# A change to a kernel

A Trainium2 kernel in raw Bass. Each change is traced through the code before it is run; then its result is given, and at the end why.

## The kernel

This version passes the check below. Parts that the changes do not touch are left out, as marked.

~~~python
from contextlib import ExitStack
import concourse.bass as bass
from concourse import mybir
P = 128
F = 128
J = 4
GE = P * J
W = 64
U = 4
GB = 8
R = 8
LAG = 2
DEN = 32
# ... lines 14 to 17 left out
Q = 4
# ... lines 19 to 23 left out
HEADS = 4
HD = F // HEADS
ED = 64
BASES = 4
# ... lines 28 to 38 left out
class Link:
    def __init__(self, eng, sem, base=0):
        self.eng, self.sem, self.base, self.n = eng, sem, base, 0
    def __call__(self, ins, wait=True):
        self.n += 1
        ins.then_inc(self.sem, 1)
        if wait:
            self.eng.wait_ge(self.sem, self.base + self.n)
class Shapes:
    def __init__(self, n_nodes, n_edges):
        self.N, self.E = n_nodes, n_edges
        self.NT = -(-n_nodes // P)
        self.NP = self.NT * P
        self.NTP = -(-self.NT // Q) * Q
# ... lines 53 to 74 left out
def bcast(ap, axis, n):
    ap = ap.unsqueeze(axis)
    shape = list(ap.shape)
    shape[axis] = n
    return ap.broadcast_to(shape)
def norm_constants(link, v, stats, mean, var, tmp):
    link(v.tensor_tensor(mean[:, :], stats[:, :, 1], stats[:, :, 4], ALU.add), False)
    link(v.tensor_tensor(tmp[:, :], stats[:, :, 1], stats[:, :, 4], ALU.subtract), False)
    link(v.tensor_tensor(var[:, :], stats[:, :, 2], stats[:, :, 5], ALU.add))
    link(v.tensor_scalar(mean[:, :], mean[:, :], 0.5, None, ALU.mult), False)
    link(v.scalar_tensor_tensor(tmp[:, :], tmp[:, :], 0.25, tmp[:, :], ALU.mult, ALU.mult), False)
    link(v.tensor_scalar(var[:, :], var[:, :], 1.0 / F, EPS, ALU.mult, ALU.add))
    link(v.tensor_tensor(var[:, :], var[:, :], tmp[:, :], ALU.add))
def setup_phase(nc, S, a, t):
    NB, NGP, NT, N, TR = S.NB, S.NGP, S.NT, S.N, S.NR // P
# ... lines 90 to 92 left out
    CHUNKS = 4
    cuts = [full_n * q // CHUNKS for q in range(CHUNKS + 1)]
    ends = cuts[:CHUNKS] + [TR]
    with ExitStack() as c:
        sb = lambda n, s, d=F32: c.enter_context(nc.sbuf_tensor(f"setup_{n}", s, d))
        sem = lambda n: c.enter_context(nc.semaphore(n))
# ... lines 99 to 114 left out
        base = sb("base", [P, NB])
# ... lines 116 to 122 left out
        loaded, consts = sem("loaded"), sem("setup_consts")
        step, found, spread = sem("setup_step"), sem("found"), sem("setup_spread")
        taken, stored = sem("taken"), sem("rows_stored")
        xs, stats = sb("xs", [P, TR, F]), sb("n0_stats", [P, NT, 6])
        mean, var, tmp = sb("n0_mean", [P, NT]), sb("n0_var", [P, NT]), sb("n0_tmp", [P, NT])
# ... lines 128 to 138 left out
        w_loaded, w_turned, w_taken, w_step, w_by_head = (sem(f"w_{n}") for n in ("loaded", "turned", "taken", "step", "by_head_made"))
# ... lines 140 to 152 left out
        for j in range(J):
            own = slice(DEN * j, DEN * j + T9)
# ... lines 155 to 291 left out
            link(v.tensor_copy(t["base"][0:1, 0:NB * P], ps_base[0:1, 0:NB * P]))
# ... lines 293 to 324 left out
            link(v.tensor_tensor(spot[:, :], t["ident"][:, :], t["attn"][:, :], ALU.mult))
            v.tensor_reduce(by_head[:, :], spot[:, :].rearrange("p (h d) -> p h d", d=HD), AX_X, ALU.add).then_inc(w_by_head, 1)
            v.wait_ge(w_by_head, 1)
            v.tensor_tensor(spot[:, :], t["proj_b"][:, 0:F], t["attn"][:, :], ALU.mult).then_inc(w_by_head, 1)
            v.wait_ge(w_by_head, 2)
            v.tensor_reduce(t["proj_b"][:, F:F + HEADS], spot[:, :].rearrange("p (h d) -> p h d", d=HD), AX_X, ALU.add).then_inc(w_by_head, 1)
# ... lines 331 to 340 left out
            link(v.tensor_copy(t["node_wT"][:, F:F + HEADS], ps_head[:, 0:HEADS]), False)
# ... lines 342 to 401 left out
def pipelined(eng, S, t, stages, in_order=None, after=None):
# ... lines 403 to 431 left out
def with_nodes(eng, S, t, stages, nodes, in_order=None, after=None, at_cut=None):
# ... lines 433 to 464 left out
    with eng.Else():
# ... lines 466 to 482 left out
        ends = max(bodies, S.PAIRS + LAG + at_most // GB) if nodes else bodies
# ... lines 484 to 488 left out
def wide_only(eng, S, t, before, in_order, after=None):
# ... lines 490 to 502 left out
def narrow_only(eng, S, t, before, stages, nodes=(), after=None):
# ... lines 504 to 508 left out
    ends = max(turns, -(-(S.PAIRS + LAG + at_most // GB) // per_body)) if nodes else turns
# ... lines 510 to 548 left out
def bin_hot(v, t, out, g, w, columns):
    own, columns = bcast(t["hi"][:, ds(g * J, J)], 2, columns.shape[1]), bcast(columns, 1, J)
# ... lines 551 to 553 left out
def tiles_of(table, at, n):
    return table.rearrange("(n p) f -> p n f", p=P)[:, ds(at, n), :]
def sum_gru_phase(nc, S, t):
    NGP, NR, PAIRS = S.NGP, S.NR, S.PAIRS
    both = t["big"]
    HI = S.NT
    with ExitStack() as c:
        sb = lambda n, s, d=F32: c.enter_context(nc.sbuf_tensor(f"L0_{n}", s, d))
        sem = lambda n: c.enter_context(nc.semaphore(f"L0_{n}"))
        ps = lambda n, s=[P, 512]: c.enter_context(nc.psum_tensor(f"L0_{n}", s, F32))
# ... lines 564 to 582 left out
        msgT, hT = sb("msgT", [P, 2 * P]), sb("hT", [P, 2 * P])
        gates, rz, cand, n_out = sb("gates", [P, 2, 4 * F]), sb("rz", [P, 2, 2 * F]), sb("cand", [P, 2, F]), sb("n_out", [P, 2, F])
        x1, h1 = sb("x1", [P, 2, F]), sb("h1", [P, 2, F])
        stats, mean, var, tmp, deg = sb("stats", [P, 2, 6]), sb("mean", [P, 2]), sb("var", [P, 2]), sb("tmp", [P, 2]), sb("deg", [P, 2])
        ps_msg, ps_h, ps_g, ps_columns = ps("ps_msg"), ps("ps_h"), ps("ps_g", [P, 2, 512]), ps("ps_columns")
        h_in, b_in, x_out, h_out = sem("h_in"), sem("b_in"), sem("x_out"), sem("h_out")
        turned, messaged, gated = sem("turned"), sem("messaged"), sem("gated")
        staged, copied, acted = sem("staged"), sem("copied"), sem("acted")
        dv = sem("dv")
        CA, C, PADS = 6, 21, NR // P - 2 * PAIRS
        block = c.enter_context(nc.Block())
        @block.sync
        def _(sp):
# ... lines 596 to 629 left out
            def store_x(m, groups):
                sp.wait_ge(dv, m * C + C + 10)
                sp.nop(nofuse=True)
                sp.dma_start(tiles_of(t["X1"], m * 2, 2), x1[:, :, :]).then_inc(x_out, 16)
# ... lines 634 to 655 left out
        def _(act):
# ... lines 657 to 664 left out
            def copy_turned(m, groups):
                act.wait_ge(turned, m + 2)
                act.wait_ge(gated, m + 1)
                act.activation(hT[:, :], ps_h[:, 0:2 * P], ACT.Copy).then_inc(copied, 1)
# ... lines 669 to 681 left out
            def normed(m, groups):
                act.wait_ge(dv, m * C + 2 * C)
                act.wait_ge(h_out, (m + PADS) * 16)
                for k in range(2):
                    act.activation(h1[:, k, :], x1[:, k, :], ACT.Relu, bias=mean[:, k:k + 1], scale=var[:, k:k + 1]).then_inc(acted, 1)
# ... lines 687 to 689 left out
        def _(v):
# ... lines 691 to 718 left out
            def add_bias(m, groups):
                link = Link(v, dv, m * C + C)
                v.wait_ge(gated, m + 2)
                link(v.tensor_tensor(gates[:, :, :], ps_g[:, :, :], bcast(t["gate_b"][:, :], 1, 2), ALU.add))
                link(v.tensor_scalar(deg[:, :], ps_h[:, 2 * P:2 * P + 2], 1.0, None, ALU.add))
            def candidate(m, groups):
                link = Link(v, dv, m * C + C + 2)
                v.wait_ge(acted, m * CA + 1)
                link(v.tensor_tensor(cand[:, :, :], rz[:, :, 0:F], gates[:, :, 3 * F:4 * F], ALU.mult))
                link(v.tensor_tensor(cand[:, :, :], cand[:, :, :], gates[:, :, 2 * F:3 * F], ALU.add))
            def mix(m, groups):
                link = Link(v, dv, m * C + C + 4)
                v.wait_ge(acted, m * CA + 2)
# ... lines 732 to 743 left out
            def scales(m, groups):
                link = Link(v, dv, m * C + C + 17)
                v.wait_ge(acted, m * CA + 4)
# ... lines 747 to 756 left out
        def _(pe):
# ... lines 758 to 781 left out
            def turn(m, groups):
                pe.wait_ge(h_in, m * 16 + 16)
                pe.wait_ge(copied, m * 2 + 2)
                pe.wait_ge(dv, m * C + 2)
                for k in range(2):
                    mm = pe.transpose(ps_h[:, k * P:(k + 1) * P], h_a[:, k, :], t["ident"][:, :])
                mm.then_inc(turned, 1)
# ... lines 789 to 819 left out
def sum_gcn_phase(nc, S, t):
    NGP, NT, NR, PAIRS = S.NGP, S.NT, S.NR, S.PAIRS
    acc = t["big"]
    with ExitStack() as c:
        sb = lambda n, s, d=F32: c.enter_context(nc.sbuf_tensor(f"L1_{n}", s, d))
        sem = lambda n: c.enter_context(nc.semaphore(f"L1_{n}"))
        ps = lambda n: c.enter_context(nc.psum_tensor(f"L1_{n}", [P, 512], F32))
# ... lines 827 to 829 left out
        HI, NU = S.NT, max(S.SETS) * BQ
        before, past, every = sb("before", [P, P], BF16), sb("past", [P, P], BF16), sb("every", [P, P], BF16)
        lower, upto = sb("lower", [P, P]), sb("upto", [P, P])
        units, units_i, firsts, ends = sb("units", [P, S.CHUNKS]), sb("units_i", [P, S.CHUNKS], I32), sb("firsts", [P, S.CHUNKS, P]), sb("ends", [P, S.CHUNKS])
# ... lines 834 to 844 left out
        consts, prep, hot, coeffed, copied, dv = (sem(n) for n in ("consts", "prep", "hot", "coeffed", "copied", "dv"))
# ... lines 846 to 849 left out
        hT, prod, zeros = sb("hT", [P, 2 * P]), sb("prod", [P, 2, BASES * F]), sb("zeros", [P, 1, BASES * F])
        stats, mean, var, tmp, deg = sb("stats", [P, 2, 6]), sb("mean", [P, 2]), sb("var", [P, 2]), sb("tmp", [P, 2]), sb("deg", [P, NT])
        ps_a, ps_h2, ps_b = ps("ps_a"), ps("ps_h2"), ps("ps_b")
        h_in, x_out, hb_out, degrees = sem("h_in"), sem("x_out"), sem("hb_out"), sem("degrees")
        mixed, based, rooted, finished, node_dv = (sem(n) for n in ("mixed", "based", "rooted", "finished", "node_dv"))
        C, CF, PADS = 30, 5, NR // P - 2 * PAIRS
        block = c.enter_context(nc.Block())
        @block.sync
        def _(sp):
            sp.wait_ge(degrees, 2)
            for q in range(PADS):
                sp.dma_start(tiles_of(t["HB"], 2 * PAIRS + q, 1), zeros[:, :, :]).then_inc(hb_out, 16)
                sp.dma_start(tiles_of(t["X2"], 2 * PAIRS + q, 1), zeros[:, :, 0:F]).then_inc(x_out, 16)
            def load_ids(i, r, w, s):
                if s % IB == 0:
# ... lines 865 to 867 left out
                    sp.dma_start(types[:, k, :, :], bcast(t["rows"][ds(i * GB + s, IB), IDS - 1, :], 0, T50)).then_inc(ids_in[k], 16)
# ... lines 869 to 892 left out
        def _(act):
# ... lines 894 to 896 left out
            act.activation(deg[:, :], deg[:, :], ACT.Sqrt).then_inc(degrees, 1)
            act.sem_inc(finished, CF)
            def give_indices(i, r, w, s):
                act.wait_ge(multiplied, r * GB + s + 1)
                act.activation(slot[:, s % R, :], t["src_i"][:, ds((i * GB + s) * J, J)], ACT.Copy).then_inc(idx_ready, 1)
            def store_coefficients(i, r, w, s):
# ... lines 903 to 906 left out
                act.activation(coef[:, k, s % IB, :], ps_coef[0:3 * BASES, :], ACT.Copy).then_inc(copied, 1)
# ... lines 908 to 911 left out
            def root_first(m, groups):
                act.wait_ge(node_dv, m * C + C + 12)
                act.activation(var[:, :], var[:, :], ACT.Sqrt).then_inc(rooted, 1)
            def root_second(m, groups):
                act.wait_ge(node_dv, m * C + C + 27)
                act.activation(var[:, :], var[:, :], ACT.Sqrt).then_inc(rooted, 1)
            def normed(m, groups):
                act.wait_ge(node_dv, m * C + 2 * C)
                act.wait_ge(based, m * 3 + 1)
                for k in range(2):
                    act.activation(h2[:, k, :], x2[:, k, :], ACT.Relu, bias=mean[:, k:k + 1], scale=var[:, k:k + 1]).then_inc(finished, 1)
            def copy_turned(m, groups):
                act.wait_ge(based, m * 3 + 4)
                act.activation(hT[:, :], ps_h2[:, 0:2 * P], ACT.Copy).then_inc(finished, 1)
            def copy_first(m, groups):
                act.wait_ge(based, m * 3 + 5)
                act.wait_ge(hb_out, (m + PADS) * 16)
                act.activation(prod[:, 0, :], ps_b[:, :], ACT.Copy).then_inc(finished, 1)
            def copy_second(m, groups):
                act.wait_ge(based, m * 3 + 6)
                act.activation(prod[:, 1, :], ps_b[:, :], ACT.Copy).then_inc(finished, 1)
            def load_nodes(m, groups):
                act.wait_ge(node_dv, m * C + 20)
                act.dma_start(h_n[:, :, :], tiles_of(t["H1"], m * 2, 2)).then_inc(h_in, 16)
                act.dma_start(x_n[:, :, :], tiles_of(t["X1"], m * 2, 2)).then_inc(h_in, 16)
            def store_x(m, groups):
                act.wait_ge(node_dv, m * C + C + 18)
                act.dma_start(tiles_of(t["X2"], m * 2, 2), x2[:, :, :]).then_inc(x_out, 16)
            def store_products(m, groups):
                act.wait_ge(finished, m * CF + 2 * CF)
                act.dma_start(tiles_of(t["HB"], m * 2, 2), prod[:, :, :]).then_inc(hb_out, 16)
# ... lines 943 to 951 left out
        def _(v):
            v.memset(zeros[:, :, :], 0.0).then_inc(degrees, 1)
            v.memset(t["dinv_src"][:, :], 0.0).then_inc(degrees, 1)
# ... lines 955 to 981 left out
            v.reciprocal(deg[:, :], deg[:, :]).then_inc(degrees, 1)
            v.wait_ge(degrees, 5)
            v.scalar_tensor_tensor(t["dinv_src"][:, 0:NT], t["deg_src"][:, :], 0.5, deg[:, :], ALU.is_gt, ALU.mult).then_inc(degrees, 1)
# ... lines 985 to 988 left out
            for k in range(S.CHUNKS):
                own = slice(S.FIRST_UNIT[k], S.FIRST_UNIT[k] + NU)
                v.tensor_scalar(reached[0:HI, :], unit_row[0:HI, :], ends[0:HI, k:k + 1], None, ALU.is_ge).then_inc(planned, 1)
# ... lines 992 to 1031 left out
            def scale(m, groups):
                link = Link(v, node_dv, m * C + C + 1)
                v.wait_ge(mixed, m * 2 + 2)
                v.wait_ge(x_out, (m + PADS) * 16)
                v.wait_ge(finished, m * CF + 2)
                for k in range(2):
                    link(v.scalar_tensor_tensor(x2[:, k, :], ps_a[:, 2 * P + k * F:2 * P + (k + 1) * F], t["dinv_in"][:, ds(m * 2 + k, 1)],
                                                t["gcn_b"][:, :], ALU.mult, ALU.add), k == 1)
                for k in range(2):
                    link(v.bn_stats(stats[:, k:k + 1, :], x2[:, k:k + 1, :]), k == 1)
                norm_constants(link, v, stats, mean, var, tmp)
            def norm(m, groups):
                link = Link(v, node_dv, m * C + C + 12)
                v.wait_ge(rooted, m * 2 + 1)
                v.wait_ge(h_in, m * 32 + 32)
                link(v.reciprocal(var[:, :], var[:, :]))
                for k in range(2):
                    link(v.tensor_scalar(x2[:, k, :], x2[:, k, :], mean[:, k:k + 1], var[:, k:k + 1], ALU.subtract, ALU.mult), k == 1)
                link(v.tensor_tensor(x2[:, :, :], x2[:, :, :], bcast(t["gcn_gamma"][:, :], 1, 2), ALU.mult))
                link(v.tensor_tensor(x2[:, :, :], x2[:, :, :], bcast(t["gcn_beta"][:, :], 1, 2), ALU.add))
                link(v.tensor_tensor(x2[:, :, :], x2[:, :, :], x_n[:, :, :], ALU.add))
                for k in range(2):
                    link(v.bn_stats(stats[:, k:k + 1, :], x2[:, k:k + 1, :]), k == 1)
            def spread_second(m, groups):
                norm_constants(Link(v, node_dv, m * C + C + 20), v, stats, mean, var, tmp)
            def scales(m, groups):
                link = Link(v, node_dv, m * C + C + 27)
                v.wait_ge(rooted, m * 2 + 2)
                link(v.reciprocal(var[:, :], var[:, :]))
                link(v.tensor_tensor(var[:, :], var[:, :], t["dinv_src"][:, ds(m * 2, 2)], ALU.mult))
                link(v.scalar_tensor_tensor(mean[:, :], mean[:, :], -1.0, var[:, :], ALU.mult, ALU.mult), False)
            with_nodes(v, S, t, [(3, make_hots), (1, find_bins), (0, find_ranks), (0, add)],
                       [(1, add_own), (3, scale), (5, norm), (6, spread_second), (8, scales)],
# ... lines 1065 to 1067 left out
            link(v.scalar_tensor_tensor(place_off[:, :].rearrange("p (g j) -> p g j", j=J), t["hi"][:, last:].rearrange("p (g j) -> p g j", j=J),
                                        float(HI) - 0.5, bcast(trash[:, :], 1, NGP - S.CUTS[-2] * GB), ALU.is_gt, ALU.mult), False)
# ... lines 1070 to 1073 left out
        def _(pe):
# ... lines 1075 to 1079 left out
            pe.matmul(ps_b[0:HI, 0:S.CHUNKS], upto[0:HI, 0:HI], units[0:HI, :], start=True, stop=True).then_inc(planned, 1)
# ... lines 1081 to 1084 left out
            def begin_chunk(k, groups):
                if groups:
                    pe.wait_ge(ranked, groups)
                pe.matmul(seen, firsts[0:HI, k, :], bcast(lower[0:HI, 0:HI], 1, J), start=True, stop=False, skip_group_check=True)
            def rank_within(i, r, w, s):
# ... lines 1090 to 1092 left out
                for j in range(J - 1):
                    mm = pe.matmul(seen[:, j + 1:J, :], every[:, :], bcast(bins[:, k, j, :], 1, J - 1 - j),
                                   start=False, stop=False, skip_group_check=True)
                mm.then_inc(within, 1)
            def rank_past(i, r, w, s):
# ... lines 1098 to 1100 left out
                for j in range(1, J):
                    pe.matmul(seen[:, 0:j, :], every[:, :], bcast(bins[:, k, j, :], 1, j),
# ... lines 1103 to 1108 left out
                pe.matmul(ps_coef[0:3 * BASES, :], t["relation"][0:T50, :], type_hot[:, s % 2, :], start=True, stop=True).then_inc(coeffed, 1)
            def multiply(i, r, w, s):
                n, k = r * GB + s, s % R
                pe.wait_ge(made, n + 1)
                pe.wait_ge(added, n + 2)
                pe.wait_ge(gathered[k], r * (16 * J) + 16 * J)
                for j in range(J):
                    mm = pe.matmul(ps_sum[s % 2][:, 0:W], rows[:, k, j, :], onehot[:, s % U, j, :], start=(j == 0), stop=(j == J - 1))
                mm.then_inc(multiplied, 1)
            def turn(m, groups):
                pe.wait_ge(h_in, m * 32 + 32)
                pe.wait_ge(node_dv, m * C + 3)
                for k in range(2):
                    mm = pe.transpose(ps_a[:, k * P:(k + 1) * P], h_n[:, k, :], t["ident"][:, :])
                mm.then_inc(mixed, 1)
            def mix(m, groups):
                pe.wait_ge(node_dv, m * C + C + 1)
                for k in range(2):
                    mm = pe.matmul(ps_a[:, 2 * P + k * F:2 * P + (k + 1) * F], aggs[:, k * P:(k + 1) * P], t["gcn_wT"][:, :], start=True, stop=True)
                mm.then_inc(mixed, 1)
            def turn_normed(m, groups):
                pe.wait_ge(finished, m * CF + CF + 2)
                for k in range(2):
                    mm = pe.transpose(ps_h2[:, k * P:(k + 1) * P], h2[:, k, :], t["ident"][:, :])
                mm.then_inc(based, 1)
            def base_first(m, groups):
                pe.wait_ge(finished, m * CF + CF + 3)
                pe.matmul(ps_b[:, :], hT[:, 0:P], t["bases"][:, :], start=True, stop=True).then_inc(based, 1)
            def base_second(m, groups):
                pe.wait_ge(finished, m * CF + CF + 4)
                pe.matmul(ps_b[:, :], hT[:, P:2 * P], t["bases"][:, :], start=True, stop=True).then_inc(based, 1)
# ... lines 1140 to 1242 stand in the diff
    first = cuts[1] + 2
    inner = sum(S.SETS[:-1])
    starts = [first + sum(S.SETS[:k]) for k in range(S.CHUNKS)]
    assert starts[-1] < turns and all(cuts[k + 1] + 2 <= starts[k] for k in range(S.CHUNKS - 1))
    wide = eng.value_load(t["wide"][0:1, 0:1], min_val=0, max_val=1)
    def step(i, s, at=None, skip=False):
        for ahead, stage in stages:
            n = s + ahead
            if not isinstance(i, int) or 0 <= i * U + n < turns * U:
                stage(i + n // U, i + n // U, None, n % U)
        if at is not None:
            for q in range(BQ * s // U, BQ * (s + 1) // U):
                block_step(at, q, skip=skip)
    def block_step(at, q, done=False, skip=False):
        for behind, block in blocks:
            if (not done or behind > 0) and not (skip and q < behind):
                block(at + (q - behind) // BQ, (q - behind) % BQ)
    def finish(at):
        for behind, block in blocks:
            for q in range(-behind, 0):
                block(at - 1, q % BQ)
    def rows_of(lo, hi):
        for q in range(BQ):
            block_step(lo, q, skip=True)
        with eng.Fori(lo + 1, hi) as i:
            for q in range(BQ):
                block_step(i, q)
        finish(hi)
    with eng.If(wide > 0):
        with eng.Fori(0, turns) as i:
# ... lines 1273 to 1278 left out
        if blocks:
            t["widely"][0] = True
            rows_of(0, sum(S.SETS))
            t["widely"][0] = False
    with eng.Else():
        for s in range(-max(ahead for ahead, _ in stages), 0):
            step(0, s)
        with eng.Fori(0, first) as i:
# ... lines 1287 to 1290 left out
        if blocks:
            for s in range(U):
                step(first, s, 0, True)
            with eng.Fori(first + 1, starts[1]) as i:
                for s in range(U):
                    step(i, s, i - first)
            for k in range(1, S.CHUNKS - 1):
                if after is not None:
                    after(cuts[k + 1], k + 1)
                with eng.Fori(starts[k], starts[k + 1]) as i:
                    for s in range(U):
                        step(i, s, i - first)
            finish(inner)
        else:
            with eng.Fori(first, starts[-1]) as i:
# ... lines 1306 to 1312 left out
        if blocks:
            rows_of(inner, sum(S.SETS))
def relation_phase(nc, S, t):
    NGP, R2, R4, R3 = S.NGP, 2, 4, 3
    ROWS, NB = IDS + 3 * BASES, sum(S.SETS) * BQ
    real = S.NG
    acc = t["big"]
    with ExitStack() as c:
        sb = lambda n, s, d=F32: c.enter_context(nc.sbuf_tensor(f"msg_{n}", s, d))
        sem = lambda n: c.enter_context(nc.semaphore(f"msg_{n}"))
        ps = lambda n, s: c.enter_context(nc.psum_tensor(f"msg_{n}", s, F32))
# ... lines 1324 to 1332 left out
        ps_dst, ps_c = ps("ps_dst", [P, 512]), ps("ps_c", [P, 2, 512])
        ps_msg = [ps(f"ps_msg{k}", [P, 512]) for k in range(R2)]
        ps_sum, ps_columns = [ps(f"ps_sum{k}", [P, 512]) for k in range(R2)], ps("ps_columns", [P, 512])
        loaded, landed = [sem(f"loaded{k}") for k in range(R4)], [sem(f"landed{k}") for k in range(R4)]
# ... lines 1337 to 1343 left out
        def _(sp):
            def load(i, r, w, s):
                n, g = r * U + s, i * U + s
                sp.wait_ge(spread, n + 1)
                sp.dma_start(rows[:, s, :], t["rows"][ds(g, 1), :, :].rearrange("a m e -> (a m) e")).then_inc(loaded[s], 16)
                at = window_start(sp, S, t, g, w)
                sp.wait_ge(mixed, n + 1)
                sp.nop(nofuse=True)
                sp.dma_start(hb[:, s, :, :].rearrange("p q f -> p (q f)"),
                             t["HB"][ds(at, W), :].rearrange("n (c f) -> (n c) f", c=2)).then_inc(loaded[s], 16)
            def chunk_landed(turns, k):
                skipped = NGP - real if k == S.CHUNKS else 0
                for q in range(R4):
                    sp.wait_ge(landed[q], (turns - (q >= U - skipped)) * (16 * J) + 16 * J)
            def return_rows(i, q):
                if q % 2 == 0:
# ... lines 1360 to 1362 left out
                    sp.dma_start(back[:, q // 2, :, :], tiles_of(t["sorted"], b * 4, 8)).then_inc(returned[q // 2], 16)
            with_blocks(sp, S, t, [(0, load)], [(0, return_rows)], after=chunk_landed)
        @block.gpsimd
        def _(pool):
            for k in range(R4):
                for j in range(J):
                    pool.dma_start(out[:, k, j, :], t["HB"][0:P, 0:WR]).then_inc(landed[k], 16)
            def scatter(i, r, w, s):
                if w is None and isinstance(i, int) and i * U + s >= real:
                    return
                if w is not None:
                    pool.wait_ge(landed[s - 1], r * (16 * J) + (16 * J) * (1 + (s > 0)))
                    pool.nop(nofuse=True)
                for j in range(J):
                    pool.wait_ge(out_copied, r * U + s + 1 + R4)
                    pool.nop(nofuse=True)
                    pool.indirect_dma_start(t["sorted"], bass.IndirectOffsetOnAxis(ap=idx[:, s, j:j + 1], axis=0),
                                            out[:, s, j, :], None, **({} if w is None else {"compute_op": ALU.add})).then_inc(landed[s], 16)
            with_blocks(pool, S, t, [(0, scatter)], [])
        @block.scalar
        def _(act):
            act.sem_inc(dst_copied, 1)
            act.sem_inc(out_copied, R4)
            def copy_dst(i, r, w, s):
# ... lines 1387 to 1389 left out
                act.activation(dst_sp[:, s % R2, :, :], by_tile(ps_dst[:, :]), ACT.Copy).then_inc(dst_copied, 1)
            def copy_out(i, r, w, s):
                n, g = r * U + s, i * U + s
                act.wait_ge(landed[s], r * (16 * J) + 16 * J)
# ... lines 1394 to 1396 left out
                act.activation(out[:, s, :, 0:F], ps_msg[s % R2][:, :].rearrange("p (j f) -> p j f", j=J), ACT.Copy).then_inc(out_copied, 1)
            with_blocks(act, S, t, [(1, copy_dst), (0, copy_out)], [])
        @block.vector
        def _(v):
# ... lines 1401 to 1422 left out
            def find_own(i, q):
# ... lines 1424 to 1426 left out
                own, columns = bcast(back[:, q // 2, q % 2 * 4:q % 2 * 4 + 4, F], 2, P), bcast(ps_columns[:, 0:P], 1, 4)
# ... lines 1428 to 1444 left out
        def _(pe):
# ... lines 1446 to 1448 left out
            def spread_rows(i, r, w, s):
                n = r * U + s
                pe.wait_ge(loaded[s], r * 32 + 32)
# ... lines 1452 to 1474 left out
def wide_logit_phase(nc, S, attr, t):
    full, rest = S.E // GE, S.E % GE
    CA = 7
    with ExitStack() as c:
        sb = lambda n, s, d=F32: c.enter_context(nc.sbuf_tensor(f"log_{n}", s, d))
        given = iter(t["sems"][0:20])
        sem = lambda n: next(given)
        ps = lambda n, s: c.enter_context(nc.psum_tensor(f"log_{n}", s, F32))
# ... lines 1483 to 1494 left out
        attr_in, stored = [sem(f"attr_in{k}") for k in range(2)], [sem(f"stored{k}") for k in range(2)]
# ... lines 1496 to 1501 left out
        def _(sp):
            whole = attr[0:full * GE, :].rearrange("(g p j) d -> g p (j d)", p=P, j=J)
            def turn(i, r, w):
                for s in range(U):
                    n, k = r * U + s, s % 2
                    sp.wait_ge(at_turned, n + 1)
                    if not isinstance(i, int) or i * U + s < full:
                        sp.dma_start(at_in[:, k, :], whole[ds(i * U + s, 1), :, :].rearrange("a p d -> (a p) d")
                                     ).then_inc(attr_in[k], 16)
                    elif i * U + s == full and rest:
                        m = rest // J
                        tail = attr[full * GE:S.E, :].rearrange("(p j) d -> p (j d)", j=J)
                        other = attr[0:(P - m) * J, :].rearrange("(p j) d -> p (j d)", j=J)
                        sp.dma_start(at_in[m:P, k, :], other).then_inc(pad_in, 16)
                        sp.wait_ge(pad_in, (w * 16 + 16) if w is not None else 16)
                        sp.dma_start(at_in[0:m, k, :], tail).then_inc(attr_in[k], 16)
                    else:
                        sp.dma_start(at_in[:, k, :], whole[0]).then_inc(attr_in[k], 16)
# ... lines 1520 to 1535 left out
        def _(act):
            def before():
                for k in range(2):
                    act.dma_start(xs[:, k, :], t["X3"][0:P * J, :].rearrange("(p j) f -> p (j f)", j=J)).then_inc(stored[k], 16)
# ... lines 1540 to 1542 left out
            def give_indices(i, r, w, s):
                act.wait_ge(projected, r * U + s + 1)
                act.activation(slot[:, s, :], t["src_i"][:, ds((i * U + s) * J, J)], ACT.Copy).then_inc(idx_ready, 1)
            def copy_attributes(i, r, w, s):
# ... lines 1547 to 1549 left out
                act.activation(atT[:, :], ps_at[:, 0:J * ED], ACT.Copy).then_inc(at_copied, 1)
            def store_x(i, r, w, s):
                n, g, k = r * U + s, i * U + s, s % 2
                act.wait_ge(projected, n + U + 1)
                act.wait_ge(stored[k], r * (16 * (U // 2)) + 16 * (s // 2) + 16)
                act.wait_ge(valued, n * CA + 1)
                act.activation(xs[:, k, :], ps_x[k][:, :], ACT.Copy).then_inc(x_copied, 1)
                act.wait_ge(x_copied, n + 3)
                act.dma_start(edges[ds(g, 1), :, :].rearrange("a p d -> (a p) d"), xs[:, k, :]).then_inc(stored[k], 16)
            def after(turns):
                for k in range(2):
                    act.wait_ge(stored[k], turns * (U // 2) * 16 + 16)
            wide_only(act, S, t, before, (give_indices, copy_attributes, store_x), after)
        @block.tensor
        def _(pe):
# ... lines 1565 to 1587 left out
            def turn_values(i, r, w, s):
                n, k = r * U + s, s % 2
                pe.wait_ge(valued, n * CA + 3 * CA)
# ... lines 1591 to 1596 left out
            def turn_top(i, r, w, s):
# ... lines 1598 to 1600 left out
                pe.transpose(ps_top[0:2, k * P:(k + 1) * P], top[:, k, :], t["ident"][:, :]).then_inc(top_turned, 1)
            wide_only(pe, S, t, before, (turn_attributes, project, turn_values, turn_top))
        @block.vector
        def _(v):
            def before():
                v.memset(most, -BIG).then_inc(merged, 1)
                v.sem_inc(merged, 1)
                v.sem_inc(valued, 2 * CA)
                v.sem_inc(topped, 2)
            def values(i, r, w, s):
# ... lines 1611 to 1615 left out
                v.wait_ge(valued, n * CA + 2 * CA)
# ... lines 1617 to 1638 left out
def wide_attention_phase(nc, S, t):
    H4 = J * HEADS
    with ExitStack() as c:
        sb = lambda n, s, d=F32: c.enter_context(nc.sbuf_tensor(f"att_{n}", s, d))
        given = iter(t["sems"][20:40])
        sem = lambda n: next(given)
        ps = lambda n: [c.enter_context(nc.psum_tensor(f"att_{n}{k}", [P, 512], F32)) for k in range(2)]
# ... lines 1646 to 1663 left out
        def _(sp):
# ... lines 1665 to 1671 left out
            def load(i, r, w, s):
                sp.wait_ge(weighed, r * U + s + 1)
                sp.nop(nofuse=True)
                sp.dma_start(xe[:, s, :], edges[ds(i * U + s, 1), :, :].rearrange("a p d -> (a p) d")).then_inc(x_in[s], 16)
            wide_only(sp, S, t, lambda: None, (load, load_most))
        @block.vector
        def _(v):
            def before():
                v.memset(acc, 0.0).then_inc(added, 1)
                v.memset(t["big"][:, 1, :], 0.0).then_inc(added, 1)
# ... lines 1682 to 1687 left out
            def weigh(i, r, w, s):
# ... lines 1689 to 1693 left out
                v.tensor_tensor(xw[:, s, :, 0:F].rearrange("p j (h d) -> p j h d", d=HD),
                                xe[:, s, :].rearrange("p (j h d) -> p j h d", j=J, d=HD),
                                bcast(xw[:, s, :, F:F + HEADS], 3, HD), ALU.mult).then_inc(weighed, 1)
# ... lines 1697 to 1785 left out
def soft_phase(nc, S, attr, t, y):
# ... lines 1787 to 1789 left out
    with ExitStack() as c:
        sb = lambda n, s, d=F32: c.enter_context(nc.sbuf_tensor(f"soft_{n}", s, d))
        given = iter(t["sems"])
        sem = lambda n: next(given)
        ps = lambda n: c.enter_context(nc.psum_tensor(f"soft_{n}", [P, 512], F32))
# ... lines 1795 to 1821 left out
        head, aggs, hT, x3, res = sb("head", [P, F]), sb("aggs", [P, 2 * P]), sb("hT", [P, 2 * P]), sb("x3", [P, 2, F]), sb("res", [P, 2, F])
        stats, mean, var, tmp = sb("stats", [P, 2, 6]), sb("mean", [P, 2]), sb("var", [P, 2]), sb("tmp", [P, 2])
        h_in, x_in, y_out, mixed, node_dv, rooted = (sem(n) for n in ("h_in", "x_in", "y_out", "mixed", "node_dv", "rooted"))
        C = 20
# ... lines 1826 to 1863 left out
                sp.dma_start(x3[:, :, :], tiles_of(t["X3"], m * 2, 2)).then_inc(x_in, 16)
# ... lines 1865 to 1892 left out
        def _(act):
# ... lines 1894 to 1932 left out
            def root(m):
                act.wait_ge(node_dv, m * C + C + 14)
                act.activation(var[:, :], var[:, :], ACT.Sqrt).then_inc(rooted, 1)
# ... lines 1936 to 2016 left out
        def _(v):
            CH = 6
            starts = {}
            def before():
# ... lines 2021 to 2033 left out
                for j in range(J):
                    own = slice(DEN * j, DEN * j + HEADS)
                    v.tensor_copy(head[own, :].rearrange("h (a d) -> h a d", d=HD), bcast(t["ident"][own, own], 2, HD)).then_inc(consts, 1)
# ... lines 2037 to 2115 left out
            def add_bias(m):
                link = Link(v, node_dv, m * C + C + 4)
                v.wait_ge(mixed, m * 2 + 2)
                if not isinstance(m, int) or m > 0:
                    v.wait_ge(y_out, m * 16)
                link(v.tensor_tensor(res[:, :, :], ps_out[:, 2 * P:4 * P].rearrange("p (n f) -> p n f", n=2), bcast(t["out_b"][:, :], 1, 2),
                                     ALU.add), False)
# ... lines 2123 to 2141 left out
def output_phase(nc, S, t, y):
    TURNS = S.NTP // Q
    full, rest = S.N // P, S.N % P
    acc, den = t["big"][:, 0, :], t["big"][:, 1, :]
    with ExitStack() as c:
        sb = lambda n, s, d=F32: c.enter_context(nc.sbuf_tensor(f"out_{n}", s, d))
        sem = lambda n: c.enter_context(nc.semaphore(f"out_{n}"))
        ps = lambda n, s: c.enter_context(nc.psum_tensor(f"out_{n}", s, F32))
        res = sb("res", [P, S.NTP, F])
        hT, aggs = sb("hT", [P, Q * P]), sb("aggs", [P, Q * P])
        stats = sb("stats", [P, S.NTP, 6])
        mean, var, tmp = (sb(n, [P, S.NTP]) for n in ("mean", "var", "tmp"))
        head = sb("head", [P, F])
        ps_o, ps_den = ps("ps_o", [P, 512]), ps("ps_den", [P, 512])
        h_in, pe_done, dv = sem("h_in"), sem("pe_done"), sem("dv")
        dv2, (roots, stored) = sem("dv2"), t["sems"][39:41]
        C, C2 = 6 + Q, 7
# ... lines 2159 to 2170 left out
                    sp.dma_start(acc[:, ds(i * (Q * F), Q * F)].rearrange("p (n f) -> p n f", f=F), tiles_of(t["X3"], i * Q, Q)
                                 ).then_inc(h_in, 16)
# ... lines 2173 to 2196 left out
        def _(v):
            wide = v.value_load(t["wide"][0:1, 0:1], min_val=0, max_val=1)
            with v.If(wide > 0):
                v.memset(head[:, :], 0.0).then_inc(dv, 1)
                v.wait_ge(dv, 1)
                for j in range(J):
                    own = slice(DEN * j, DEN * j + HEADS)
                    v.tensor_copy(head[own, :].rearrange("h (a d) -> h a d", d=HD), bcast(t["ident"][own, own], 2, HD)).then_inc(dv, 1)
# ... lines 2205 to 2250 left out
def build_program(nc, a, out, kind="Internal"):
    S = Shapes(a["x"].shape[0], a["src"].shape[0])
# ... lines 2253 to 2269 left out
    with ExitStack() as c:
        sb = lambda n, s, d=F32: c.enter_context(nc.sbuf_tensor(n, s, d))
        t["ident"] = sb("ident", [P, P])
# ... lines 2273 to 2278 left out
        t["base"] = sb("base_row", [1, S.NB * P], I32)
# ... lines 2280 to 2286 left out
        own = lambda n, s, d=F32: early.enter_context(nc.sbuf_tensor(n, s, d))
# ... lines 2288 to 2299 left out
        with nc.sbuf_tensor("sums_a", [P, 2, S.NR], F32) as t["big"]:
            sum_gru_phase(nc, S, t)
        with nc.sbuf_tensor("place", [P, S.NGP * J], I32) as t["place"]:
            with nc.sbuf_tensor("sums_c", [P, S.NR], F32) as big:
                t["big"] = big[:, :]
                sum_gcn_phase(nc, S, t)
            with nc.sbuf_tensor("sums_r", [P, (S.NT + 3) * F], F32) as big:
# ... lines 2307 to 2310 left out
        with nc.sbuf_tensor("sums_b", [P, 2, S.NR], F32) as t["big"]:
            with nc.sbuf_tensor("logits", [P, S.NGP * J * HEADS], F32) as t["logits"]:
# ... lines 2313 to 2332 left out
~~~

## The check

Each version is built for the chip and then run in the instruction-level simulator with its race detector on. The run must end, and the outputs must be finite and agree with the reference within bounds. A version can fail by a data race, a semaphore race, a deadlock, NaN or inf, wrong values, a read of memory that it has not written, or a refusal by the build. The simulator fills memory that was never written with NaN and refuses most reads of bytes that still belong to an earlier tile. The race detector takes semaphore waits and drains, with what follows from them, as order. Queue order serves between TensorE's matmuls and transposes, except in the row-tile case below; on another engine it does not order a compute instruction's write after an earlier compute instruction's read, whatever the distance. It also counts as data races, when nothing orders them, two engines on one PSUM bank and 32-partition quadrant, reads included; two matmuls from different row tiles of one tiling mode into one bank and quadrant; and two Pool instructions in which different Q7 cores both read or both write the same 16 partitions, the cores being counted from each operand's start partition. A wait on an engine's compute instruction covers its earlier compute instructions. Most reads of SBUF or PSUM bytes last written under another tensor's name are refused, padding included.

## Change 1, to the kernel above

~~~diff
--- before.py
+++ after.py
@@ -1140,103 +1140,149 @@
             with_nodes(pe, S, t, [(0, rank_within), (0, find_coefficients), (0, multiply), (0, rank_past)],
                        [(0, turn), (2, mix), (10, turn_normed), (12, base_first), (14, base_second)], at_cut=begin_chunk)
 def relation_project_phase(nc, S, t):
-    TURNS, WD, DEPTH, SLOTS = S.NTP // Q, F + HEADS, 3, 3
+    TURNS, WD, DEPTH, SLOTS, LATE = S.NTP // Q, F + HEADS, 3, 3, 6
     extra = S.NR // P - S.NTP
+    sizes = [1, 2, 3, 4] + [5] * ((TURNS - 15) // 5) + [3, 2]
+    sizes = sizes if sum(sizes) == TURNS else [1] * TURNS
+    ends = [sum(sizes[:g + 1]) for g in range(len(sizes))]
+    GROUPS = len(sizes)
+    group = lambda i: next(g for g in range(GROUPS) if i < ends[g])
+    first = lambda g: ends[g] - sizes[g]
+    biased = lambda i: 2 * max(0, i - LATE)
+    sums_at = lambda i: 1 + 8 * (i + 1) + 9 * group(i) - 2 * (0 < i == first(group(i))) + biased(i)
+    constants_at = lambda g: 1 + 8 * ends[g] + 7 * (g + 1) + 2 * g + biased(ends[g])
+    scale_at = lambda g: 1 + 8 * min(ends[g] + 1, TURNS) + 9 * (g + 1) + biased(ends[g])
+    bias_at = lambda i: 1 + 8 * min(i + LATE + 1, TURNS) + 9 * (group(i + LATE) if i + LATE < TURNS else GROUPS) + 2 * (i + 1)
+    root_at = lambda g: g + 1 + 5 * first(g)
+    normed_at = lambda i: root_at(group(i)) + 4 * (i - first(group(i)) + 1) + max(0, i - first(group(i)) - 1)
+    copied_at = lambda i: root_at(group(i)) + 5 * (i - first(group(i)) + 1) + 4 * (i + 1 < ends[group(i)])
+    turned_at = lambda i: 2 * i + (i == first(group(i)))
+    based_at = lambda i: 2 * i + 2 + (i + 1 < ends[group(i)])
     with ExitStack() as c:
         sb = lambda n, s, d=F32: c.enter_context(nc.sbuf_tensor(f"rel_{n}", s, d))
         sem = lambda n: c.enter_context(nc.semaphore(f"rel_{n}"))
         ps = lambda n, s: c.enter_context(nc.psum_tensor(f"rel_{n}", s, F32))
-        x_q, res = sb("x_q", [P, DEPTH, Q, F]), sb("res", [P, SLOTS, Q, F])
-        stats, tmp = sb("stats", [P, Q, 6]), sb("tmp", [P, Q])
-        mean, var = sb("mean", [P, Q]), sb("var", [P, Q])
-        h_q, hT, prod = sb("h_q", [P, Q, F]), sb("hT", [P, SLOTS, Q * P]), sb("prod", [P, SLOTS, Q, WD])
+        x_q, stats = sb("x_q", [P, DEPTH, Q, F]), sb("stats", [P, S.NTP, 6])
+        mean, var, tmp = (sb(n, [P, S.NTP]) for n in ("mean", "var", "tmp"))
+        h_q, hT, prod = sb("h_q", [P, 2, Q, F]), sb("hT", [P, SLOTS, Q * P]), sb("prod", [P, SLOTS, Q, WD])
         pads = sb("pads", [P, 1, WD])
-        ps_h, ps_b = ps("ps_h", [P, 512]), ps("ps_b", [P, Q, 512])
-        loaded, stored = [sem(f"loaded{k}") for k in range(DEPTH)], [sem(f"stored{k}") for k in range(SLOTS)]
+        ps_h, ps_b = ps("ps_h", [P, 2, 512]), ps("ps_b", [P, 4, 512])
+        loaded, stored, kept = [sem(f"loaded{k}") for k in range(DEPTH)], [sem(f"stored{k}") for k in range(SLOTS)], sem("kept")
         dv, acted, pe_done = sem("dv"), sem("acted"), sem("pe_done")
-        C, CA = 2 * Q + 7, Q + 2
-        E = C + Q // 2 + 2
-        landed = lambda i: i // SLOTS * 48 + 16 * extra * (i % SLOTS == 0)
+        res = t["big"][:, 0:S.NTP * F].rearrange("p (n f) -> p n f", f=F)
         block = c.enter_context(nc.Block())
         @block.sync
         def _(sp):
+            def load(i):
+                sp.dma_start(x_q[:, i % DEPTH, :, :], tiles_of(t["X2"], i * Q, Q)).then_inc(loaded[i % DEPTH], 16)
+            def store_x(i):
+                sp.wait_ge(dv, sums_at(i) - 4)
+                if i + DEPTH < TURNS:
+                    load(i + DEPTH)
+                sp.dma_start(tiles_of(t["X3"], i * Q, Q), res[:, i * Q:(i + 1) * Q, :]).then_inc(kept, 16)
+            def store_products(i):
+                sp.wait_ge(dv, bias_at(i))
+                sp.dma_start(tiles_of(t["proj"], i * Q, Q), prod[:, i % SLOTS, :, :]).then_inc(stored[i % SLOTS], 16)
+            for i in range(DEPTH):
+                load(i)
+            sp.wait_ge(dv, 1)
+            for q in range(extra):
+                sp.dma_start(tiles_of(t["proj"], S.NTP + q, 1), pads[:, :, :]).then_inc(kept, 16)
             for i in range(TURNS):
-                k = i % DEPTH
-                if i >= DEPTH:
-                    sp.wait_ge(dv, 1 + (i - DEPTH) * E + Q)
-                sp.dma_start(x_q[:, k, :, :], tiles_of(t["X2"], i * Q, Q)).then_inc(loaded[k], 16)
+                store_x(i)
+                if i >= LATE:
+                    store_products(i - LATE)
+            for i in range(TURNS - LATE, TURNS):
+                store_products(i)
+            sp.wait_ge(kept, (TURNS + extra) * 16)
+            for k in range(SLOTS):
+                sp.wait_ge(stored[k], 32 * len(range(k, TURNS, SLOTS)))
         @block.vector
         def _(v):
             def add_sums(i):
-                k, link = i % DEPTH, Link(v, dv, 1 + i * E)
-                v.wait_ge(loaded[k], (i // DEPTH + 1) * 16)
-                if i >= SLOTS:
-                    v.wait_ge(stored[i % SLOTS], landed(i))
+                link = Link(v, dv, sums_at(i) - 8)
+                v.wait_ge(loaded[i % DEPTH], (i // DEPTH + 1) * 16)
                 for q in range(Q):
-                    link(v.scalar_tensor_tensor(res[:, i % SLOTS, q, :], t["big"][:, (i * Q + q) * F:(i * Q + q + 1) * F], t["dinv_src"][:, i * Q + q:i * Q + q + 1], x_q[:, k, q, :],
+                    n = i * Q + q
+                    link(v.scalar_tensor_tensor(res[:, n, :], res[:, n, :], t["dinv_src"][:, n:n + 1], x_q[:, i % DEPTH, q, :],
                                                 ALU.mult, ALU.add), q == Q - 1)
                 for q in range(Q):
-                    link(v.bn_stats(stats[:, q:q + 1, :], res[:, i % SLOTS, q:q + 1, :]), q == Q - 1)
-                if i:
-                    v.wait_ge(acted, (i - 1) * CA + 1 + Q)
-                norm_constants(link, v, stats, mean, var, tmp)
-                assert link.n == C
+                    n = i * Q + q
+                    link(v.bn_stats(stats[:, n:n + 1, :], res[:, n:n + 1, :]), q == Q - 1)
+            def constants(g):
+                own = slice(first(g) * Q, ends[g] * Q)
+                norm_constants(Link(v, dv, constants_at(g) - 7), v, stats[:, own, :], mean[:, own], var[:, own], tmp[:, own])
+            def scale(g):
+                own, link = slice(first(g) * Q, ends[g] * Q), Link(v, dv, scale_at(g) - 2)
+                v.wait_ge(acted, root_at(g))
+                link(v.reciprocal(var[:, own], var[:, own]))
+                link(v.scalar_tensor_tensor(mean[:, own], mean[:, own], -1.0, var[:, own], ALU.mult, ALU.mult), False)
             def add_bias(i):
-                v.wait_ge(pe_done, i * 2 + 2)
-                for q in range(0, Q, 2):
-                    v.tensor_tensor(prod[:, i % SLOTS, q:q + 2, :], ps_b[:, q:q + 2, 0:WD], bcast(t["proj_b"][:, :], 1, 2), ALU.add).then_inc(dv, 1)
-            def scale(i):
-                link = Link(v, dv, 1 + i * E + C + Q // 2)
-                v.wait_ge(acted, i * CA + 1)
-                link(v.reciprocal(var[:, :], var[:, :]))
-                link(v.scalar_tensor_tensor(mean[:, :], mean[:, :], -1.0, var[:, :], ALU.mult, ALU.mult), False)
+                v.wait_ge(pe_done, based_at(i))
+                if i >= SLOTS:
+                    v.wait_ge(stored[i % SLOTS], i // SLOTS * 32)
+                for q in range(2):
+                    v.tensor_tensor(prod[:, i % SLOTS, 2 * q:2 * q + 2, :], ps_b[:, i % 2 * 2 + q, 0:2 * WD].rearrange("p (k w) -> p k w", k=2),
+                                    bcast(t["proj_b"][:, :], 1, 2), ALU.add).then_inc(dv, 1)
             v.memset(pads[:, :, :], 0.0).then_inc(dv, 1)
-            for i in range(TURNS):
-                add_sums(i)
-                if i:
-                    add_bias(i - 1)
-                else:
-                    v.sem_inc(dv, Q // 2)
-                scale(i)
-            add_bias(TURNS - 1)
+            for g in range(GROUPS):
+                for i in range(first(g), ends[g]):
+                    add_sums(i)
+                    if g and i == first(g):
+                        scale(g - 1)
+                    if i >= LATE:
+                        add_bias(i - LATE)
+                constants(g)
+            scale(GROUPS - 1)
+            for i in range(TURNS - LATE, TURNS):
+                add_bias(i)
         @block.scalar
         def _(act):
-            def store_products(i):
-                act.wait_ge(dv, 1 + (i + 1) * E + C + Q // 2 if i < TURNS - 1 else 1 + TURNS * E + Q // 2)
-                act.dma_start(tiles_of(t["proj"], i * Q, Q), prod[:, i % SLOTS, :, :]).then_inc(stored[i % SLOTS], 16)
-            act.wait_ge(dv, 1)
-            for q in range(extra):
-                act.dma_start(tiles_of(t["proj"], S.NTP + q, 1), pads[:, :, :]).then_inc(stored[0], 16)
-            for i in range(TURNS):
-                act.wait_ge(dv, 1 + i * E + C)
-                act.activation(var[:, :], var[:, :], ACT.Sqrt).then_inc(acted, 1)
-                if i:
-                    store_products(i - 1)
-                    act.wait_ge(pe_done, i * 2 - 1)
-                act.wait_ge(dv, 1 + i * E + E)
+            def root(g):
+                own = slice(first(g) * Q, ends[g] * Q)
+                act.wait_ge(dv, constants_at(g))
+                act.activation(var[:, own], var[:, own], ACT.Sqrt).then_inc(acted, 1)
+            def norm(i):
+                act.wait_ge(dv, scale_at(group(i)))
+                if i >= 2:
+                    act.wait_ge(pe_done, turned_at(i - 2))
                 for q in range(Q):
-                    act.activation(h_q[:, q, :], res[:, i % SLOTS, q, :], ACT.Relu, bias=mean[:, q:q + 1], scale=var[:, q:q + 1]).then_inc(acted, 1)
-                act.wait_ge(pe_done, i * 2 + 1)
-                act.activation(hT[:, i % SLOTS, :], ps_h[:, :], ACT.Copy).then_inc(acted, 1)
-                act.dma_start(tiles_of(t["X3"], i * Q, Q), res[:, i % SLOTS, :, :]).then_inc(stored[i % SLOTS], 16)
-                act.wait_ge(acted, i * CA + CA)
+                    n = i * Q + q
+                    act.activation(h_q[:, i % 2, q, :], res[:, n, :], ACT.Relu, bias=mean[:, n:n + 1], scale=var[:, n:n + 1]).then_inc(acted, 1)
+            def copy_turned(i):
+                act.wait_ge(pe_done, turned_at(i))
+                if i >= SLOTS:
+                    act.wait_ge(stored[i % SLOTS], i // SLOTS * 32)
+                act.activation(hT[:, i % SLOTS, :], ps_h[:, i % 2, :], ACT.Copy).then_inc(acted, 1)
+                act.wait_ge(acted, copied_at(i))
                 act.dma_start(t["H3T"][:, i * (Q * P):(i + 1) * (Q * P)], hT[:, i % SLOTS, :]).then_inc(stored[i % SLOTS], 16)
-            store_products(TURNS - 1)
-            for k in range(SLOTS):
-                act.wait_ge(stored[k], 48 * len(range(k, TURNS, SLOTS)) + 16 * extra * (k == 0))
+            for g in range(GROUPS):
+                root(g)
+                for i in range(first(g), ends[g]):
+                    norm(i)
+                    if i > first(g):
+                        copy_turned(i - 1)
+                copy_turned(ends[g] - 1)
         @block.tensor
         def _(pe):
-            for i in range(TURNS):
-                pe.wait_ge(acted, i * CA + 1 + Q)
+            def turn(i):
+                pe.wait_ge(acted, normed_at(i))
                 for q in range(Q):
-                    mm = pe.transpose(ps_h[:, q * P:(q + 1) * P], h_q[:, q, :], t["ident"][:, :])
+                    mm = pe.transpose(ps_h[:, i % 2, q * P:(q + 1) * P], h_q[:, i % 2, q, :], t["ident"][:, :])
                 mm.then_inc(pe_done, 1)
-                pe.wait_ge(acted, i * CA + CA)
-                if i:
-                    pe.wait_ge(dv, 1 + i * E + C + Q // 2)
+            def base(i):
+                pe.wait_ge(acted, copied_at(i))
+                if i >= 2:
+                    pe.wait_ge(dv, bias_at(i - 2))
                 for q in range(Q):
-                    mm = pe.matmul(ps_b[:, q, 0:WD], hT[:, i % SLOTS, q * P:(q + 1) * P], t["node_wT"][:, :], start=True, stop=True)
+                    mm = pe.matmul(ps_b[:, i % 2 * 2 + q // 2, q % 2 * WD:(q % 2 + 1) * WD], hT[:, i % SLOTS, q * P:(q + 1) * P], t["node_wT"][:, :], start=True, stop=True)
                 mm.then_inc(pe_done, 1)
+            for g in range(GROUPS):
+                for i in range(first(g), ends[g]):
+                    turn(i)
+                    if i > first(g):
+                        base(i - 1)
+                base(ends[g] - 1)
 def with_blocks(eng, S, t, stages, blocks, after=None):
     turns = S.NGP // U
     cuts = [cut * GB // U for cut in S.CUTS]
~~~

### Trace

1. The hunks, in order.
 - Constants: LATE = 6, `sizes`, and eleven count formulas over `dv`, `acted` and `pe_done`.
 - Buffers: `stats`, `mean`, `var` and `tmp` grow to NTP columns. `h_q` gets 2 slots, `ps_h` 2 banks and `ps_b` 4 banks. `res` becomes a view of `t["big"]`. A semaphore `kept` is added.
 - SP: x loads, X3 stores and pads (on `kept`), and product stores (on `stored[k]`).
 - Vector: `add_sums`, `constants(g)`, `scale(g)`, `add_bias`.
 - Scalar: `root(g)`, `norm`, `copy_turned`, with H3T stores on `stored[k]`.
 - Tensor: `turn` and `base`, staggered within a group.

2. `dv` counts. Vector emits 1 for the memset, 8 per `add_sums`, 7 per `constants`, 2 per `scale` and 2 per `add_bias`. The sizes start 1,2,3,4,5.
 - i=0: `sums_at(0)` = 1+8 = 9, and `constants_at(0)` = 1+8+7 = 16.
 - i=1 is first of group 1: `sums_at(1)` = 1+16+9-2 = 24 = 16+8. Then `scale(0)` gives 26, and `scale_at(0)` = 1+16+9 = 26.
 - i=6 opens group 3: `sums_at(6)` = 1+56+27-2 = 82. `scale(2)` gives 84 and `add_bias(0)` 86. `bias_at(0)` = 1+56+27+2 = 86.
 The formulas agree with the emission order.

3. `acted` and `pe_done` counts.
 - Group 1 (i=1,2): `root_at(1)` = 2+5 = 7. The emission is root, 4 norms and a copy (6), then the root (7).
 - norm(1) gives 11 = `normed_at(1)`, norm(2) gives 15 = `normed_at(2)`, and copy(1) gives 16 = 7+5+4 = `copied_at(1)`.
 - PE: turn0=1, base0=2, turn1=3, turn2=4, base1=5, base2=6. `turned_at(1)`=3, `turned_at(2)`=4, `based_at(1)`=5 and `based_at(2)`=6 all match.

4. Can PSUM banks collide?
 - `turn(i)` writes bank i%2 of `ps_h`, last read by copy(i-2). That copy precedes norm(i) on Scalar, and `pe.wait_ge(acted, normed_at(i))` covers it.
 - `base(i)` writes banks 2(i%2) and the next. It waits `bias_at(i - 2)`, the second of the two reads of that pair.
 - Each bank holds two disjoint 132-column outputs, each a single matmul with start=True. Clearing bits leaves data in place, as the Trainium skill's PSUM page states, and nothing accumulates. 264 fp32 fit in 512.

5. SBUF slots.
 - `h_q[:, i % 2]` is rewritten after `turned_at(i - 2)`.
 - `hT` slot i%3 was read by base(i-3), which PE issues before turn(i), and by the H3T DMA of i-3. The `stored` wait covers that DMA.
 - `x_q` is reloaded after `sums_at(i) - 4`, when all four sums are done.
 - `res` spans NTP*F, at most (NT+3)*F since NTP rounds NT up to 4, so it lies within `sums_r`. Its in-place write has the same pattern for output and input.
 - Who fills the columns past NT stands in lines left out.

6. Can different increments meet a wait on `stored[k]`? Each turn adds 16 from the products (SP) and 16 from H3T (Scalar). Both producers for turn i first wait for `i // SLOTS * 32`. No increment of turn i can therefore precede the full count of earlier turns, so the count is exact. This also means that `copy_turned(i)` requires the products of turn i-3 to have landed, although `hT` itself does not need them.

7. Does that coupling close a cycle with Vector's order? copy(j) needs `add_bias(j-3)`, which Vector issues in loop j+3. Scalar reaches root(g) only after copy(first(g)-1). Vector's `scale(g)` stands in loop first(g+1), or after the loop for the last group. So add_bias(first(g)-4), in loop first(g)+2, must come before scale(g).
 - Group 3 (size 4, first 6): copy(5) needs add_bias(2) in loop 8, and scale(3) is in loop 10. This is fine.
 - Size 5 groups: loop first+2 lies before loop first+5. This is fine.
 - The size 3 group, first T-5 (T = TURNS): copy(T-6) needs add_bias(T-9) in loop T-3, and scale is in loop T-2. This is fine.
 - The last group, size 2, first T-2: copy(T-3) needs add_bias(T-6). The loop's last turn, i = T-1, issues only add_bias(T-7). The next is in `for i in range(TURNS - LATE, TURNS)`, which stands after `scale(GROUPS - 1)`.

8. Follow this with T=40 as an example, since the real T is not printed. The sizes are 1,2,3,4, five 5s, 3, 2, so GROUPS=11 and the last group is 38,39.
 - Scalar at copy(37): turn(37) needs only base(35) before it, which waits bias_at(33), issued in loop 39. That closes.
 - It then runs `act.wait_ge(stored[i % SLOTS], i // SLOTS * 32)`: `stored[1]` >= 12*32 = 384. The turns of slot 1 before 37 are 1,4,…,34, twelve of them. Without products(34) the count stops at 368.
 - SP: `store_products(34)` waits `bias_at(34)` = 1+320+99+70 = 490.
 - Vector: after `constants(10)`, dv = 1+320+77+20+68 = 486. It then stands in `v.wait_ge(acted, root_at(g))` with root_at(10) = 11+190 = 201. Scalar stands at 199, since copy(37) and root(10) are missing.
 Scalar waits for SP, SP for Vector and Vector for Scalar. No other instruction adds to `stored[1]`; pads and X3 go to `kept`.

9. Does the fallback `[1] * TURNS` escape? There scale(4) stands in loop 5 and needs root(4), which is behind copy(3). copy(3) needs products(0), and so add_bias(0) in loop 6 or later. The same cycle closes for T ≥ 6, and the ranges of LATE presuppose T ≥ 6. Both shapes of `sizes` stall.

10. Remaining places. `add_bias` reads one PSUM tensor input with a broadcast SBUF bias, which is legal. `h_q` adds 2 KiB while the old 6 KiB `res` goes, and the statistics are small. SP's in-order loop before the tail waits only for `dv` values that Vector reaches.

11. Weighing. The counts, banks and slots hold. The cycle at the last group depends on program order alone, so it occurs on every schedule, and no earlier race was found. The forecast is a deadlock in the tail of `relation_project_phase`: Scalar in copy_turned(TURNS-3), Vector in scale(GROUPS-1), SP in store_products(TURNS-6).

Verdict before the run: it deadlocks (chance of passing: 4 in 100).

### Result

The version deadlocked.

~~~text
DeadlockException: Deadlock detected!
simulate(): machine quiescent with 24 timeline(s) still parked — deadlock:
  Core 0: ACT waits for SP, SP waits for DVE, DVE waits for ACT.
  The program has branches, so an instruction said to be still to come may never run.
  Core 0: ACT is stuck at I-15454 (Activation, kernel.py:1256): rel_stored1 (Sem247) is 208 and must be >= 224. SP I-14691 (DMACopy, kernel.py:1185) would add 16, but SP is stuck at it; 2 more instructions would add to it.
  Core 0: SP is stuck at I-14691 (DMACopy, kernel.py:1185): rel_dv (Sem250) is 309 and must be >= 313. DVE I-15166 (Reciprocal, kernel.py:1218) would add 1, but DVE is stuck at it; 13 more instructions 
~~~

## Trying a fix

Steps 7 and 8 found it. With TURNS=25, ACT needs rel_stored1 224 in `copy_turned(22)`, SP needs rel_dv 313 = `bias_at(19)`, and DVE holds 309 inside `scale(7)`; the message is cut there. `add_bias(19)` must precede that scale; step 9's fallback needs a smaller LATE.

~~~diff
--- before.py
+++ after.py
@@ -1144,5 +1144,5 @@
     extra = S.NR // P - S.NTP
     sizes = [1, 2, 3, 4] + [5] * ((TURNS - 15) // 5) + [3, 2]
-    sizes = sizes if sum(sizes) == TURNS else [1] * TURNS
+    sizes, LATE = (sizes, LATE) if sum(sizes) == TURNS else ([1] * TURNS, 3)
     ends = [sum(sizes[:g + 1]) for g in range(len(sizes))]
     GROUPS = len(sizes)
@@ -1152,6 +1152,6 @@
     sums_at = lambda i: 1 + 8 * (i + 1) + 9 * group(i) - 2 * (0 < i == first(group(i))) + biased(i)
     constants_at = lambda g: 1 + 8 * ends[g] + 7 * (g + 1) + 2 * g + biased(ends[g])
-    scale_at = lambda g: 1 + 8 * min(ends[g] + 1, TURNS) + 9 * (g + 1) + biased(ends[g])
-    bias_at = lambda i: 1 + 8 * min(i + LATE + 1, TURNS) + 9 * (group(i + LATE) if i + LATE < TURNS else GROUPS) + 2 * (i + 1)
+    scale_at = lambda g: 1 + 8 * min(ends[g] + 1, TURNS) + 9 * (g + 1) + biased(ends[g]) + 2 * (g + 1 == GROUPS)
+    bias_at = lambda i: 1 + 8 * min(i + LATE + 1, TURNS) + 9 * (group(i + LATE) if i + LATE < TURNS else GROUPS) + 2 * (i + 1) - 2 * (i == TURNS - LATE)
     root_at = lambda g: g + 1 + 5 * first(g)
     normed_at = lambda i: root_at(group(i)) + 4 * (i - first(group(i)) + 1) + max(0, i - first(group(i)) - 1)
@@ -1234,6 +1234,7 @@
                         add_bias(i - LATE)
                 constants(g)
+            add_bias(TURNS - LATE)
             scale(GROUPS - 1)
-            for i in range(TURNS - LATE, TURNS):
+            for i in range(TURNS - LATE + 1, TURNS):
                 add_bias(i)
         @block.scalar
~~~

After `constants(7)` at 309, `add_bias(19)` ends at 311 and `scale(7)` at 313, then `add_bias(20)` at 315, as the formulas now give. Its `base(19)` waits only for `add_bias(17)`, issued in turn 23, so products(19) can land and release `copy_turned(22)`. `base(22)` needs `add_bias(20)`, which follows the scale without a cycle. No semaphore or space is added. The remaining risk is a race or wrong value that the stall hid, perhaps in left-out code. Chance of passing: 82 in 100.

The patched version passed the check.

The pass confirms the new order for the 25-turn list: the cycle is cured, though no chip ran the patched version. `scale(7)` now queues behind `add_bias(19)`. "Must" is too strong: a wait on the H3T store alone, with a semaphore of its own, would also free `copy_turned`. `base(19)` does not wait "only" for `add_bias(17)`; it also needs `copied_at(19)`. The fallback's LATE of 3 did not run, and TURNS below 3 is still not handled.

## Why change 1 failed

Each engine stops at its own wait, so increments that only instructions behind that wait can lead to never arrive; the rule comes from the code. Before the change the bias was one turn late against three slots, and only the last turn's bias stood after the final `scale`, where no `root` or `scale` needed its products. A chip would hang too (not run); the hang page of the Trainium skill names unsatisfiable semaphore waits as a cause.

The trace in hindsight. The forecast was right and for the real cause. Step 7 decided it, and step 8 recounts correctly for its 40-turn example: 384 against 368, 490 against 486, 201 against 199.

Step 1 is false in "eleven count formulas"; with `biased` there are ten. It also lists 4 banks for `ps_b` as a change, but `ps_b` had four before, since Q = 4. Step 8 is too wide in "No other instruction adds to `stored[1]`": the later stores of that slot add to it too, but they stand behind the stuck waits. The counts of steps 2 and 3 recount as written.

The message's counts fit the group list and not the fallback of step 9. The fallback was not run, before or after the patch, though its cycle at LATE = 6 follows from the printed code. Step 5 left the filling of the columns past NT to lines left out. Step 8 chose its T because the real one is not printed.

To carry over. When a change delays a stage by several turns, trace its turns across all engines, both those in the loop and the remainder after it: check whether a wait that stands ahead of the stage depends, through slot reuse and a store, on that stage itself.
